# Narrowing the value rows from 32 to 17 floats between the projection and attention stages, with a new scratch layout and smaller value matmuls

A Trainium2 kernel in raw Bass, reviewed for correctness before it was run.

## The reference

~~~python
import numpy as np
import jax
import jax.numpy as jnp
def _softmax(x, axis=-1):
    return jax.nn.softmax(x, axis=axis)
def _gelu(x):
    return jax.nn.gelu(x, approximate=True)
def _silu(x):
    return jax.nn.silu(x)
def _sigmoid(x):
    return jax.nn.sigmoid(x)
def _layernorm(x, axis=-1, eps=1e-05):
    m = jnp.mean(x, axis=axis, keepdims=True)
    v = jnp.var(x, axis=axis, keepdims=True)
    return (x - m) / jnp.sqrt(v + eps)
def _scatter_add(tgt, idx, src, axis=0):
    return tgt.at[idx].add(src)
def _segment_sum(src, seg, n):
    return jax.ops.segment_sum(src, seg, n)
kernel_name = 'mk_hybrid_d1_jaxref_r4_621779'
def setup_inputs(seed: int=0):
    np.random.seed(seed)
    _w = jnp.asarray
    def _L0_attn_a_setup():
        import jax, jax.numpy as jnp
        import numpy as np
        NUM_HEADS = 16
        HIDDEN = 256
        HEAD_DIM = HIDDEN // NUM_HEADS
        GROUP_SIZE = 64
        def _attention(q, k, v, head_dim):
            scores = jnp.einsum('bghqd,bghkd->bghqk', q, k) / head_dim ** 0.5
            w = jax.nn.softmax(scores, axis=-1)
            return jnp.einsum('bghqk,bghkd->bghqd', w, v)
        key = jax.random.key(seed)
        k1, k2, k3 = jax.random.split(key, 3)
        hidden_states = jax.random.normal(k1, (2, 2048, HIDDEN), dtype=jnp.float32)
        w_qkv = jax.random.normal(k2, (3 * HIDDEN, HIDDEN), dtype=jnp.float32) * 0.02
        b_qkv = jax.random.normal(k3, (3 * HIDDEN,), dtype=jnp.float32) * 0.02
        return {'hidden_states': hidden_states, 'w_qkv': w_qkv, 'b_qkv': b_qkv}
    _L0_attn_a_in = _L0_attn_a_setup()
    def _L0_attn_b_setup():
        import jax, jax.numpy as jnp
        import numpy as np
        HIDDEN = 256
        HEADS = 16
        BATCH = 2
        SEQ = 512
        key = jax.random.key(seed)
        k1, k2, k3 = jax.random.split(key, 3)
        x = jax.random.normal(k1, (BATCH, SEQ, HIDDEN), dtype=jnp.float32)
        w_qkv = jax.random.normal(k2, (3 * HIDDEN, HIDDEN), dtype=jnp.float32)
        w_o = jax.random.normal(k3, (HIDDEN, HIDDEN), dtype=jnp.float32)
        return {'x': x, 'w_qkv': w_qkv, 'w_o': w_o}
    _L0_attn_b_in = _L0_attn_b_setup()
    def _L0_ffn_setup():
        import jax, jax.numpy as jnp
        import numpy as np
        key = jax.random.key(seed)
        k1, k2, k3, k4 = jax.random.split(key, 4)
        B, T, M = (4, 512, 256)
        E, F = (16, 1024)
        x = jax.random.normal(k1, (B, T, M), dtype=jnp.float32) * 0.02
        Wg = jax.random.normal(k2, (M, E), dtype=jnp.float32) * 0.02
        w1 = jax.random.normal(k3, (E, M, F), dtype=jnp.float32) * 0.02
        w2 = jax.random.normal(k4, (E, F, M), dtype=jnp.float32) * 0.02
        return {'x': x, 'Wg': Wg, 'w1': w1, 'w2': w2}
    _L0_ffn_in = _L0_ffn_setup()
    _d = {'L0_attn_a_hidden_states': _L0_attn_a_in['hidden_states'], 'L0_attn_a_w_qkv': _L0_attn_a_in['w_qkv'], 'L0_attn_a_b_qkv': _L0_attn_a_in['b_qkv'], 'L0_attn_b_w_qkv': _L0_attn_b_in['w_qkv'], 'L0_attn_b_w_o': _L0_attn_b_in['w_o'], 'L0_ffn_Wg': _L0_ffn_in['Wg'], 'L0_ffn_w1': _L0_ffn_in['w1'], 'L0_ffn_w2': _L0_ffn_in['w2']}
    _x0 = _d['L0_attn_a_hidden_states']
    _d['L0_attn_a_hidden_states'] = jax.random.normal(jax.random.fold_in(jax.random.key(seed), 1), (16, 1024, 256), dtype=_x0.dtype)
    del _x0
    return _d
def reference(L0_attn_a_hidden_states, L0_attn_a_w_qkv, L0_attn_a_b_qkv, L0_attn_b_w_qkv, L0_attn_b_w_o, L0_ffn_Wg, L0_ffn_w1, L0_ffn_w2):
    def _L0_attn_a_ref(hidden_states, w_qkv, b_qkv):
        import jax, jax.numpy as jnp
        import numpy as np
        NUM_HEADS = 16
        HIDDEN = 256
        HEAD_DIM = HIDDEN // NUM_HEADS
        GROUP_SIZE = 64
        def _attention(q, k, v, head_dim):
            scores = jnp.einsum('bghqd,bghkd->bghqk', q, k) / head_dim ** 0.5
            w = jax.nn.softmax(scores, axis=-1)
            return jnp.einsum('bghqk,bghkd->bghqd', w, v)
        b, n, _ = hidden_states.shape
        h, d, G = (NUM_HEADS, HEAD_DIM, GROUP_SIZE)
        ng = n // G
        half = G // 2
        qkv = hidden_states @ w_qkv.T + b_qkv
        qkv = qkv.reshape(b, n, 3, h, d).transpose(2, 0, 3, 1, 4)
        q, k, v = (qkv[0], qkv[1], qkv[2])
        def grp(x):
            return x.reshape(b, h, ng, G, d).transpose(0, 2, 1, 3, 4)
        q, k, v = (grp(q), grp(k), grp(v))
        q1, q2 = (q[:, :, :, :half], q[:, :, :, half:])
        k1, k2 = (k[:, :, :, :half], k[:, :, :, half:])
        v1, v2 = (v[:, :, :, :half], v[:, :, :, half:])
        q2 = jnp.roll(q2, -half, axis=2)
        k2 = jnp.roll(k2, -half, axis=2)
        v2 = jnp.roll(v2, -half, axis=2)
        out1 = _attention(q1, k1, v1, d)
        out2 = _attention(q2, k2, v2, d)
        out = jnp.concatenate([out1, out2], axis=3)
        out = jnp.concatenate([out[:, :, :, :half], jnp.roll(out[:, :, :, half:], half, axis=2)], axis=3)
        out = out.transpose(0, 2, 1, 3, 4).reshape(b, n, h * d)
        return out
    def _L0_attn_b_ref(x, w_qkv, w_o):
        import jax, jax.numpy as jnp
        import numpy as np
        HIDDEN = 256
        HEADS = 16
        BATCH = 2
        SEQ = 512
        b, s, hid = x.shape
        heads = HEADS
        d = hid // heads
        qkv = x @ w_qkv.T * hid ** (-0.5)
        qkv = qkv.reshape(b, s, 3, heads, d)
        q = jnp.transpose(qkv[:, :, 0], (0, 2, 1, 3))
        k = jnp.transpose(qkv[:, :, 1], (0, 2, 1, 3))
        v = jnp.transpose(qkv[:, :, 2], (0, 2, 1, 3))
        scores = jnp.einsum('bhqd,bhkd->bhqk', q, k) * d ** (-0.5)
        attn = jax.nn.softmax(scores, axis=-1) * (s / np.sqrt(s - 1.0))
        out = jnp.einsum('bhqk,bhkd->bhqd', attn, v) * s ** (-0.5)
        out = jnp.transpose(out, (0, 2, 1, 3)).reshape(b, s, hid)
        return out @ w_o.T * hid ** (-0.5)
    def _L0_ffn_ref(x, Wg, w1, w2):
        import jax, jax.numpy as jnp
        import numpy as np
        d = x.shape[-1]
        xr = x.reshape(-1, d)
        S = xr.shape[0]
        E = Wg.shape[1]
        C = (S + E - 1) // E
        gate = jax.nn.softmax(xr @ Wg, axis=-1)
        idx = jnp.argmax(gate, axis=1)
        gates_s = jnp.take_along_axis(gate, idx[:, None], axis=1)[:, 0]
        onehot = jax.nn.one_hot(idx, E, dtype=jnp.int32)
        loc = jnp.sum((jnp.cumsum(onehot, axis=0) - 1) * onehot, axis=1)
        valid = loc < C
        loc_pad = jnp.minimum(loc, C)
        dispatched = jnp.zeros((E, C + 1, d), dtype=x.dtype).at[idx, loc_pad].set(xr)
        dispatched = dispatched[:, :C]
        h = jax.nn.relu(jnp.einsum('ecm,emf->ecf', dispatched, w1))
        expert_out = jnp.einsum('ecf,efm->ecm', h, w2)
        gathered = expert_out[idx, jnp.minimum(loc, C - 1)]
        combined = gathered * (gates_s * valid.astype(x.dtype))[:, None]
        return combined.reshape(x.shape)
    x = L0_attn_a_hidden_states
    x = x + _L0_attn_a_ref(_layernorm(x, axis=-1), L0_attn_a_w_qkv, L0_attn_a_b_qkv)
    x = x + _L0_ffn_ref(_layernorm(x, axis=-1), L0_ffn_Wg, L0_ffn_w1, L0_ffn_w2)
    x = x + _L0_attn_b_ref(_layernorm(x, axis=-1), L0_attn_b_w_qkv, L0_attn_b_w_o)
    x = x + _L0_ffn_ref(_layernorm(x, axis=-1), L0_ffn_Wg, L0_ffn_w1, L0_ffn_w2)
    return x
_drawn_inputs = setup_inputs
def setup_inputs(seed=0):
    import zlib
    import numpy as np
    out = dict(_drawn_inputs(seed))
    spreads = {}
    factors = {}
    for name, (base, spread) in spreads.items():
        noise = np.random.default_rng([zlib.crc32(name.encode()), seed]).standard_normal(out[name].shape)
        drawn = base * np.exp(spread * noise) if base else spread * noise
        out[name] = jnp.asarray(drawn.astype(out[name].dtype))
    for name, factor in factors.items():
        out[name] = (out[name] * factor).astype(out[name].dtype)
    return out
~~~

## The kernel before

This version passed the check below.

Parts that the change does not touch are left out, as marked.

~~~python
from contextlib import ExitStack
import concourse.bass as bass
from concourse import mybir
ALU = mybir.AluOpType
ACT = mybir.ActivationFunctionType
AX_X = mybir.AxisListType.X
F32 = mybir.dt.float32
F32R = mybir.dt.float32r
BF16 = mybir.dt.bfloat16
U32 = mybir.dt.uint32
EPS = 1e-5
def tools(nc, ctx, stage):
    own = []
    def sb(name, shape, dt):
        return ctx.enter_context(nc.sbuf_tensor(f"{stage}_{name}", shape, dt))
    def ps(name, shape):
        return ctx.enter_context(nc.psum_tensor(f"{stage}_{name}", shape, F32))
    def sem(name):
        own.append(nc.alloc_semaphore(f"{stage}_{name}"))
        return own[-1]
    def give_back():
        nc.clear_and_free_semaphores(own)
        nc.all_engine_barrier()
    ctx.callback(give_back)
    return sb, ps, sem
def row(view, g):
    if isinstance(g, int):
        return view[g]
# ... lines 29 to 62 left out
class Shared:
    def __init__(self, nc, ctx):
        self.ident = ctx.enter_context(nc.sbuf_tensor("ident", [128, 128], F32))
        self.eps = ctx.enter_context(nc.sbuf_tensor("eps", [128, 1], F32))
        made = ctx.enter_context(nc.semaphore("shared_made"))
        self.settled = ctx.enter_context(nc.semaphore("shared_settled"))
# ... lines 69 to 79 left out
def window_attention_stage(nc, T, x, wT, bias, att):
    N, D = x.shape
    G = 512
    NG = N // G
    H, HD, W = 16, 16, 32
    NW = G // W
    xg_ = x.rearrange("(g t p) d -> g p t d", t=4, p=128)
    ag = att.rearrange("(g t p) d -> g p t d", t=4, p=128)
    with ExitStack() as ctx:
        sb, ps, sem = tools(nc, ctx, "a")
        X = [sb(f"x{s}", [128, 4, D], F32) for s in range(2)]
        AT = [sb(f"at{s}", [128, 4, D], F32) for s in range(2)]
        XN = [sb(f"xn{s}", [128, 4, D], F32) for s in range(2)]
        xhi = sb("xhi", [128, 2, G], F32R)
        xlo = sb("xlo", [128, 2, G], F32R)
        QT = [sb(f"qT{s}", [128, 2, G], F32) for s in range(2)]
        KT = sb("kT", [128, 2, G], F32)
        KBD = [sb(f"kbd{s}", [128, 2, NW, 8, W], F32) for s in range(2)]
        VA = [sb(f"va{s}", [128, 4, H, 32], F32) for s in range(2)]
        PR = [sb(f"p{s}", [128, H, W], F32) for s in range(2)]
        PC = [sb(f"pc{s}", [128, H, W], F32) for s in range(2)]
        PT = [sb(f"pt{s}", [128, H, 128], F32) for s in range(2)]
        OT = [sb(f"oT{s}", [128, 4, 128], F32) for s in range(2)]
        O = [sb(f"o{s}", [128, H, HD], F32) for s in range(2)]
# ... lines 104 to 132 left out
        PARTS = [(0,), (1, 2), (3, 4), (5, 6, 7)]
        KEYS = [(), (), (0, 5), (5, 8)]
# ... lines 135 to 137 left out
        def _(sp):
# ... lines 139 to 144 left out
            def group(g, s, i):
                if not last_ones(g, 2):
                    sp.wait_ge(xn_ready, g + 1)
                    sp.dma_start(X[s][:], row(xg_, g + 2)).then_inc(x_loaded[s], 16)
                if not (isinstance(g, int) and g == 0):
                    store(g - 1, 1 - s)
            def store(g, s):
                sp.wait_ge(o_used, 4 * g + 4)
                sp.dma_start(row(ag, g), AT[s][:]).then_inc(att_stored[s], 16)
            groups(sp, NG, group)
            store(NG - 1, 1)
# ... lines 156 to 158 left out
        def _(pool):
# ... lines 160 to 166 left out
            for s in range(2):
                nc.gpsimd.memset(PT[s][:], 0.0)
                nc.gpsimd.memset(VA[s][:], 0.0).then_inc(pool_seq, 1)
            pool.wait_ge(pool_seq, 5)
            for s in range(2):
                nc.gpsimd.memset(VA[s][:, :, :, HD:HD + 1], 1.0).then_inc(set_up, 1)
            pool.wait_ge(w_loaded, 48)
            def group(g, s, i):
                for t in range(4):
# ... lines 176 to 178 left out
                    nc.gpsimd.tensor_tensor(AT[s][:, t, :].rearrange("p (a j d) -> p j a d", a=2, d=HD), O[t % 2][:].rearrange("p (j a) d -> p j a d", a=2),
                                            b_v[:].rearrange("p (j a d) -> p j a d", a=2, d=HD), ALU.add).then_inc(o_used, 1)
            groups(pool, NG, group)
        @block.scalar
        def _(act):
            act.wait_ge(set_up, 2)
            def norm_scale(g):
                act.wait_ge(stats_ready, g + 1)
# ... lines 187 to 214 left out
            def exps(n, b):
                act.wait_ge(s_shifted, n + 1)
                nc.scalar.activation(PR[b][:], PR[b][:], ACT.Exp, scale=HD ** -0.5).then_inc(p_ready, 1)
            def spread_weights(n, b):
                act.wait_ge(pc_ready, n + 1)
# ... lines 220 to 224 left out
            def take_values(n, b):
                act.wait_ge(pv_done, n + 1)
                after(act, turned, n - 1)
                nc.scalar.activation(OT[b][:], psO[:], ACT.Copy).then_inc(oT_ready, 1)
            norm_scale(0)
            norm_scale(1)
# ... lines 231 to 276 left out
        def _(dve):
            dve.wait_ge(w_loaded, 48)
            dve.wait_ge(set_up, 2)
            nc.vector.tensor_copy(w_hi[:], w_raw[:]).then_inc(w_hi_ready, 1)
            dve.wait_ge(w_hi_ready, 1)
# ... lines 282 to 330 left out
            def divide(n, b):
                dve.wait_ge(turned, n + 1)
                nc.vector.reciprocal(rden[:].rearrange("p (c h) -> p c h", c=4), psX[:, :, :, HD]).then_inc(rden_ready, 1)
                dve.wait_ge(rden_ready, n + 1)
                after(dve, o_used, n - 1)
                nc.vector.tensor_tensor(O[b][:].rearrange("p (c h) d -> p c h d", c=4), psX[:, :, :, 0:HD],
                                        rden[:].rearrange("p (c h) -> p c h", c=4).unsqueeze(3).broadcast_to([128, 4, 4, HD]), ALU.mult).then_inc(o_ready, 1)
            for g in range(2):
                statistics(g, g, 0)
# ... lines 340 to 446 left out
class Router:
    E = 16
    def __init__(self, nc, ctx, n_tokens):
        self.n_tiles = n_tokens // 128
        self.C = (n_tokens + self.E - 1) // self.E
        self.tokens = ctx.enter_context(nc.sbuf_tensor("route_tokens", [128, self.n_tiles], U32))
def routing_stage(nc, T, R, stage, x, Wg, table, att=None, x_out=None):
    N, D = x.shape
    E, C = R.E, R.C
    TI = 8 if N % 1024 == 0 else 4
    G = 128 * TI
    NG = N // G
    NONE = float(1 << 20)
# ... lines 460 to 464 left out
    with ExitStack() as ctx:
        sb, ps, sem = tools(nc, ctx, stage)
        X = [sb(f"x{s}", [128, TI, D], F32) for s in range(2)]
        XN = [sb(f"xn{s}", [128, TI, D], F32) for s in range(2)]
        xT = [sb(f"xT{s}", [128, 2, G], F32) for s in range(2)]
        if att is not None:
            A = [sb(f"att{s}", [128, 16, TI, 16], F32) for s in range(2)]
            XO = [sb(f"xo{s}", [128, TI, D], F32) for s in range(2)]
            att_loaded, xo_stored = [sem(f"att_loaded{s}") for s in range(2)], [sem(f"xo_stored{s}") for s in range(2)]
            xo_ready = sem("xo_ready")
        else:
            XO = X
# ... lines 477 to 515 left out
        def _(sp):
            sp.dma_start(wg[:], Wg.rearrange("(k p) e -> p k e", p=128)).then_inc(wg_loaded, 16)
            def load(g, s):
                sp.dma_start(X[s][:], row(xg_, g)).then_inc(x_loaded[s], 16)
                if att is not None:
                    for a in range(2):
                        sp.dma_start(A[s][64 * a:64 * a + 64], row(attg, g)[a].rearrange("A c (j d) -> A c j d", d=16)).then_inc(att_loaded[s], 16)
            for g in range(2):
                load(g, g)
            sp.wait_ge(set_up, 1)
            sp.dma_start(table.rearrange("(p n) o -> p n o", p=128), blank[:]).then_inc(table_clear, 16)
            def group(g, s, i):
                if att is not None:
                    sp.wait_ge(xo_ready, TI * g + TI)
                    sp.dma_start(row(xog, g), XO[s][:]).then_inc(xo_stored[s], 16)
                if not (isinstance(g, int) and g + 2 >= NG):
                    sp.wait_ge(xn_ready, g + 1)
# ... lines 533 to 538 left out
        def _(pool):
# ... lines 540 to 547 left out
            nc.gpsimd.affine_select(out=earlier[:], in_=earlier[:], compare_op=ALU.is_ge, fill=0.0, base=-1,
                                    pattern=[[1, 128]], channel_multiplier=-1).then_inc(set_up, 1)
            pool.wait_ge(table_clear, 16)
            def group(g, s, i):
# ... lines 552 to 583 left out
        def _(dve):
            dve.wait_ge(set_up, 1)
            ROUTE_OPS = 9
            seq = Seq(dve, dve_seq, ROUTE_OPS)
# ... lines 588 to 690 left out
        def _(pe):
            pe.wait_ge(wg_loaded, 16)
            pe.wait_ge(set_up, 1)
            def transposes(g, s):
                pe.wait_ge(xn_ready, g + 1)
# ... lines 696 to 708 left out
            def places(g, s):
                pe.wait_ge(onehot_ready, g + 1)
                after(pe, targets_ready, g - 1)
                for t in range(TI):
                    nc.tensor.matmul(psC[s][:, t, :], earlier[:], onehot[s][:, t, :], start=True, stop=False)
                    for before in range(t):
                        nc.tensor.matmul(psC[s][:, t, :], ones[:], onehot[s][:, before, :], start=False, stop=False)
                    last = nc.tensor.matmul(psC[s][:, t, :], ones[:], counted[s][:], start=False, stop=True)
                last.then_inc(places_done, 1)
            transposes(0, 0)
# ... lines 719 to 726 left out
def expert_stage(nc, T, R, stage, x, table, w1, w2):
    N = x.shape[0]
    E, D, F = w1.shape
    C = R.C
    G = 512 if C % 1024 == 0 else C // 2
    TI = G // 128
    NG = E * C // G
    NF = F // 128
    with ExitStack() as ctx:
# ... lines 736 to 739 left out
        XG = [sb(f"xg{q}", [128, TI, D], F32) for q in range(4)]
        XN = sb("xn", [128, TI, D], F32)
# ... lines 742 to 755 left out
        Y = [sb(f"y{s}", [128, TI, D], F32) for s in range(2)]
# ... lines 757 to 767 left out
        def load_weights(sp, e):
            sp.dma_start(w1_raw[:], row(w1.rearrange("e (k p) f -> e p k f", p=128), e)).then_inc(w_loaded, 16)
            sp.dma_start(w2_raw[:], row(w2.rearrange("e (f p) d -> e p f d", p=128), e)).then_inc(w_loaded, 16)
        QUARTERS = [(w1_raw, w1_hi, w1_lo, 0), (w1_raw, w1_hi, w1_lo, 1), (w2_raw, w2_hi, w2_lo, 0), (w2_raw, w2_hi, w2_lo, 1)]
        def quarter(w, part):
# ... lines 773 to 855 left out
        def _(dve):
# ... lines 857 to 929 left out
            add_outputs(NG - 1, 1, E - 1, (NG - 1) % 4)
        @block.tensor
        def _(pe):
            def transposes(g):
                pe.wait_ge(xn_ready, g + 1)
                after(pe, lo_ready, g)
                for t in range(TI):
                    for k in range(2):
                        last = nc.tensor.transpose(psT[:, k, 128 * t:128 * t + 128], XN[:, t, 128 * k:128 * k + 128], T.ident[:])
                last.then_inc(xT_done, 1)
            def up(g, s, e, ws, f):
# ... lines 941 to 966 left out
                        up(g + 1, 1 - s, e + s, ws if s == 0 else 1 - ws, 0)
                    if f == 4 and next_is_there(g):
                        transposes(g + 1)
                    down(g, s, e, ws, f)
            all_groups(pe, group)
def projection_stage(nc, T, stage, x, wT, qk, v):
    N, D = x.shape
    G = 512
    NG = N // G
    H, HD = 16, 16
    xg_ = x.rearrange("(g t p) d -> g p t d", t=4, p=128)
    qkb = qk.rearrange("r (b h) d n -> b r (h d) n", h=H)
    vb = v.rearrange("(b h) p k w -> b p h k w", h=H)
    with ExitStack() as ctx:
        sb, ps, sem = tools(nc, ctx, stage)
        X = [sb(f"x{s}", [128, 4, D], F32) for s in range(2)]
        XN = [sb(f"xn{s}", [128, 4, D], F32) for s in range(2)]
        xhi = [sb(f"xhi{s}", [128, 2, G], F32R) for s in range(2)]
        xlo = [sb(f"xlo{s}", [128, 2, G], F32R) for s in range(2)]
        QKH = [sb(f"qkh{s}", [128, 4, G], F32R) for s in range(2)]
        QKL = [sb(f"qkl{s}", [128, 4, G], F32R) for s in range(2)]
        VA = [sb(f"va{s}", [128, H, 4, 32], F32) for s in range(2)]
        stats = sb("stats", [128, 4, 6], F32)
        mv = sb("mv", [128, 4, 2], F32)
        std = sb("std", [128, 4], F32)
        rstd = sb("rstd", [128, 4], F32)
        w_raw = sb("w_raw", [128, 2, 3 * D], F32)
        w_hi = sb("w_hi", [128, 2, 3 * D], F32R)
        w_lo = sb("w_lo", [128, 2, 3 * D], F32R)
        psT = ps("psT", [128, 2, G])
        psQ = [ps(f"psQ{s}", [128, G]) for s in range(2)]
        psV = [ps(f"psV{s}", [128, 2, D]) for s in range(2)]
        w_loaded, w_hi_ready, w_ready, set_up = sem("w_loaded"), sem("w_hi_ready"), sem("w_ready"), sem("set_up")
        x_loaded, qkv_stored = [sem(f"x_loaded{s}") for s in range(2)], [sem(f"qkv_stored{s}") for s in range(2)]
        stats_ready, std_ready, xn_ready = sem("stats_ready"), sem("std_ready"), sem("xn_ready")
        xT_done, hi_ready, lo_ready = sem("xT_done"), sem("hi_ready"), sem("lo_ready")
# ... lines 1003 to 1008 left out
        def _(sp):
            sp.dma_start(w_raw[:], wT.rearrange("(k p) n -> p k n", p=128)).then_inc(w_loaded, 16)
            for g in range(2):
                sp.dma_start(X[g][:], xg_[g]).then_inc(x_loaded[g], 16)
            def store_qkv(g, s, i):
                half = slice(G * s, G * s + G)
                sp.wait_ge(qk_lo_ready, 4 * g + 4)
                for part in range(2):
                    cs = slice(2 * part, 2 * part + 2)
                    for r, buf in ((2 * part, QKH), (2 * part + 1, QKL)):
                        sp.dma_start(row(qkb, i)[r, :, half].rearrange("(c p) n -> p c n", p=128), buf[s][:, cs, :].bitcast(F32)).then_inc(qkv_stored[s], 16)
                sp.wait_ge(v_ready, 2 * g + 2)
                sp.dma_start(row(vb, i)[:, :, 4 * s:4 * s + 4, :], VA[s][:]).then_inc(qkv_stored[s], 16)
            def group(g, s, i):
                if next_is_there(g, 2):
                    sp.wait_ge(xn_ready, g + 1)
                    sp.dma_start(X[s][:], row(xg_, g + 2)).then_inc(x_loaded[s], 16)
                if not (isinstance(g, int) and g == 0):
                    store_qkv(g - 1, 1 - s, i if s == 1 else i - 1)
            groups(sp, NG, group)
            store_qkv(NG - 1, 1, NG // 2 - 1)
            for s in range(2):
                sp.wait_ge(qkv_stored[s], 80 * (NG // 2))
        @block.gpsimd
        def _(pool):
            for s in range(2):
                nc.gpsimd.memset(VA[s][:], 0.0).then_inc(set_up, 1)
            pool.wait_ge(set_up, 2)
            for s in range(2):
                nc.gpsimd.memset(VA[s][:, :, :, HD:HD + 1], 1.0).then_inc(set_up, 1)
        @block.scalar
        def _(act):
            act.wait_ge(set_up, 4)
            def deviation(g):
                act.wait_ge(stats_ready, g + 1)
                nc.scalar.activation(std[:], mv[:, :, 1], ACT.Sqrt, bias=T.eps[:]).then_inc(std_ready, 1)
            def split_hi(g, s):
                act.wait_ge(xT_done, g + 1)
                after(act, v_done, 2 * g - 2)
                nc.scalar.activation(xhi[s][:], psT[:], ACT.Copy).then_inc(hi_ready, 1)
            deviation(0)
            split_hi(0, 0)
            deviation(1)
            def group(g, s, i):
                after(act, qkv_stored[s], 80 * i)
                for c in range(4):
                    act.wait_ge(qk_done, 4 * g + c + 1)
# ... lines 1056 to 1058 left out
                for c in range(2):
                    act.wait_ge(v_done, 2 * g + c + 1)
                    nc.scalar.activation(VA[s][:, :, 2 * c:2 * c + 2, 0:HD].rearrange("p h t d -> p t h d"),
                                         psV[c][:].rearrange("p t (h d) -> p t h d", h=H), ACT.Copy, scale=D ** -0.5).then_inc(v_ready, 1)
                if next_is_there(g, 2):
# ... lines 1064 to 1066 left out
        def _(dve):
# ... lines 1068 to 1116 left out
            groups(dve, NG, group)
        @block.tensor
        def _(pe):
            pe.wait_ge(w_ready, 1)
            def transposes(g, s):
                pe.wait_ge(xn_ready, g + 1)
                after(pe, lo_ready, g)
                for t in range(4):
                    for k in range(2):
                        last = nc.tensor.transpose(psT[:, k, 128 * t:128 * t + 128], XN[s][:, t, 128 * k:128 * k + 128], T.ident[:])
                last.then_inc(xT_done, 1)
            transposes(0, 0)
# ... lines 1129 to 1144 left out
def attention_stage(nc, T, stage, x, qk, v, woT, out):
    N, D = x.shape
    S = 1024
    B = N // S
    H, HD = 16, 16
    PB = H // 2
    NP = B * PB
    KC = S // 128
    QROW, MROW = 48, 50
    NG = 21
    OUT_SCALE = S / float(S - 1) ** 0.5 * S ** -0.5 * D ** -0.5
    xb = x.rearrange("(b q c p) d -> b c q p d", q=4, c=2, p=128)
    ob = out.rearrange("(b q c p) d -> b c q p d", q=4, c=2, p=128)
    qkp = qk.rearrange("r (u x) d n -> u x r d n", x=2)
    vp = v.rearrange("(u x) p k w -> u p x k w", x=2)
    with ExitStack() as ctx:
        sb, ps, sem = tools(nc, ctx, stage)
        Q = [sb(f"q{j}", [128, S], F32R) for j in range(4)]
        K = [sb(f"k{j}", [128, S], F32R) for j in range(4)]
        V = [sb(f"v{j}", [128, 2, KC, 32], F32) for j in range(4)]
        P = sb("p", [128, 4 * KC, 512], F32)
        best = [sb(f"best{s}", [128, 2, 2, KC], F32) for s in range(2)]
        mx = [sb(f"mx{s}", [128, 2 * KC], F32) for s in range(2)]
        nm = [sb(f"nm{s}", [2 * KC, 128], F32) for s in range(2)]
        nm_hi = [sb(f"nm_hi{s}", [2 * KC, 128], F32R) for s in range(2)]
        nm_lo = [sb(f"nm_lo{s}", [2 * KC, 128], F32R) for s in range(2)]
        OT = sb("oT", [128, 512], F32)
        rden = sb("rden", [128, 2, KC], F32)
        O = sb("o", [128, KC, D], F32)
        oT = [sb(f"ofT{s}", [128, 256], F32) for s in range(2)]
        oT_hi = sb("oT_hi", [128, 2, S], F32R)
        oT_lo = sb("oT_lo", [128, 2, S], F32R)
        X = [sb(f"x{r}", [128, D], F32) for r in range(4)]
        Y = [sb(f"y{r}", [128, D], F32) for r in range(4)]
# ... lines 1179 to 1182 left out
        psE = ps("psE", [128, 3, 512])
        psO = ps("psO", [128, 512])
        w_loaded, w_hi_ready, w_ready, ones_ready = sem("w_loaded"), sem("w_hi_ready"), sem("w_ready"), sem("ones_ready")
        qkv_loaded = [sem(f"qkv_loaded{j}") for j in range(4)]
        max_loaded = [sem(f"max_loaded{j}") for j in range(4)]
        x_loaded = [sem(f"x_loaded{r}") for r in range(4)]
        y_stored = [sem(f"y_stored{r}") for r in range(4)]
        m_done, m_taken, mx_ready, mT_done = sem("m_done"), sem("m_taken"), sem("mx_ready"), sem("mT_done")
        nm_ready, nm_hi_ready, nm_lo_ready = sem("nm_ready"), sem("nm_hi_ready"), sem("nm_lo_ready")
        e_done, p_ready, pv_done = sem("e_done"), sem("p_ready"), sem("pv_done")
        oT_ready, t_done, o_ready, rden_ready = sem("oT_ready"), sem("t_done"), sem("o_ready"), sem("rden_ready")
        xo_done, xo_taken, xo_hi_ready, xo_lo_ready = sem("xo_done"), sem("xo_taken"), sem("xo_hi_ready"), sem("xo_lo_ready")
        wo_done, y_scaled, y_ready = sem("wo_done"), sem("y_scaled"), sem("y_ready")
        block = ctx.enter_context(nc.Block())
        GROUPS = [(3 * g // 2, 2) if g % 2 == 0 else ((3 * g + 1) // 2, 1) for g in range(NG)]
        HOLDS = [next(g for g in range(NG) if GROUPS[g][0] + GROUPS[g][1] > u) for u in range(4 * KC)]
        LEAD = 6
        OUT_AT, MAX_AT, VALUES_AT, NORM_AT = 9, 13, 4, 5
        def there(p, end=NP):
            return not (isinstance(p, int) and p >= end)
        def first(p):
            return isinstance(p, int) and p <= 0
        def batches(pair):
            for b in range(B):
                for pb in range(PB):
                    pair(b * PB + pb, pb, b)
        def ahead(pp, pb, i):
            return (pp + 1, (pb + 1) % 4, i + LEAD) if i < KC - LEAD else (pp + 2, (pb + 2) % 4, i + LEAD - KC)
        def turn_of(pp, pb, b, n):
            return b * 2 + (pb + n) // 4
        def turned_unit(pp, pb):
            return pp - 4, (pb + 4) % 8 // 4, pb % 4
        def out_unit(pp, pb, b):
            return pp - 9, (b - 1, pb - 1) if pb > 0 else (b - 2, PB - 1)
        def has_turned(pp):
            return not (isinstance(pp, int) and pp < 4)
        def has_out(pp):
            return not (isinstance(pp, int) and pp < 9)
        @block.sync
        def _(sp):
            def load_pair(pp, j):
                for a in range(2):
                    r = 64 * a
                    sp.dma_start(Q[j][r:r + 32, :].bitcast(F32), row(qkp, pp)[a, 0:2]).then_inc(qkv_loaded[j], 16)
                    sp.dma_start(Q[j][r + 32:r + 48, :].bitcast(F32), row(qkp, pp)[a, 0]).then_inc(qkv_loaded[j], 16)
                    sp.dma_start(K[j][r:r + 16, :].bitcast(F32), row(qkp, pp)[a, 2]).then_inc(qkv_loaded[j], 16)
                    sp.dma_start(K[j][r + 16:r + 48, :].bitcast(F32), row(qkp, pp)[a, 2:4]).then_inc(qkv_loaded[j], 16)
                sp.dma_start(V[j][:], row(vp, pp)).then_inc(qkv_loaded[j], 16)
            def load_max(pp, j):
                sp.wait_ge(nm_lo_ready, pp + 1)
                for a in range(2):
                    r = 64 * a + QROW
                    sp.dma_start(Q[j][r:r + 1, :].bitcast(F32), nm_hi[j % 2][KC * a:KC * a + KC, :].bitcast(F32)).then_inc(max_loaded[j], 16)
                    sp.dma_start(Q[j][r + 1:r + 2, :].bitcast(F32), nm_lo[j % 2][KC * a:KC * a + KC, :].bitcast(F32)).then_inc(max_loaded[j], 16)
            def load_x(b, n):
                sp.dma_start(X[n % 4][:], row(xb, b)[n // 4, n % 4]).then_inc(x_loaded[n % 4], 16)
            def store_out(u, b, n):
                sp.wait_ge(y_ready, u + 1)
                T.settle(sp)
                sp.dma_start(row(ob, b)[n // 4, n % 4], Y[n % 4][:]).then_inc(y_stored[n % 4], 16)
                if n < 4:
                    load_x(b, n + 4)
# ... lines 1245 to 1253 left out
            def pair(pp, pb, b):
                if there(pp + 3):
                    after(sp, e_done, pp * NG)
                    T.settle(sp)
                    after(sp, pv_done, pp * KC)
                    T.settle(sp)
                    load_pair(pp + 3, (pb + 3) % 4)
# ... lines 1261 to 1265 left out
            batches(pair)
            store_out(NP - 9, B - 2, PB - 1)
            for n in range(PB):
                store_out(PB * B - PB + n, B - 1, n)
            for r in range(4):
                sp.wait_ge(y_stored[r], 32 * B)
        @block.gpsimd
        def _(pool):
# ... lines 1274 to 1285 left out
            def split_out(u, slot, k, m, b):
                span = slice(256 * m, 256 * m + 256)
                pool.wait_ge(xo_taken, u + 1)
                T.settle(pool)
                after(pool, wo_done, PB * (b - 1) + 2 * m + 2)
                T.settle(pool)
                nc.gpsimd.tensor_copy(oT_hi[:, k, span], oT[slot][:]).then_inc(xo_hi_ready, 1)
# ... lines 1293 to 1312 left out
            for m in range(4):
                split_out(NP - 4 + m, m % 2, 1, m, B - 1)
            add_x(NP - 9, B - 2, PB - 1)
            for n in range(PB):
                add_x(PB * B - PB + n, B - 1, n)
        @block.scalar
        def _(act):
            act.wait_ge(w_loaded, 16)
            nc.scalar.activation(w_hi[:], w_raw[:], ACT.Copy).then_inc(w_hi_ready, 1)
            def take_max(p, j):
                act.wait_ge(mT_done, p + 1)
                after(act, nm_lo_ready, p - 1)
                nc.scalar.activation(nm[j % 2][:], psE[0:2 * KC, 2, 0:128], ACT.Copy, scale=-1.0).then_inc(nm_ready, 1)
            def exps(pp, g):
                u, n = GROUPS[g]
                act.wait_ge(e_done, NG * pp + g + 1)
                if (u + n - 1) % 4 < n:
                    after(act, pv_done, KC * (pp - 1) + (u + n - 1) // 4 + 1)
                src = psE[:, 0:2, :] if n == 2 else psE[:, 2:3, :]
                nc.scalar.activation(P[:, u:u + n, :], src, ACT.Exp, scale=HD ** -0.5).then_inc(p_ready, 1)
            def take_values(p):
                act.wait_ge(pv_done, KC * p + KC)
                after(act, t_done, p)
                nc.scalar.activation(OT[:], psO[:], ACT.Copy).then_inc(oT_ready, 1)
            def take_out(u, slot, bank):
                act.wait_ge(xo_done, u + 1)
# ... lines 1339 to 1359 left out
            for m in range(4):
                take_out(NP - 4 + m, m % 2, psM[m // 2][:, m % 2, :])
            scale_y(NP - 9, B - 2, PB - 1, psE[:, 0, :])
            for n in range(PB):
                scale_y(PB * B - PB + n, B - 1, n, psE[:, (n + 1) % 3, :])
        @block.vector
        def _(dve):
            def maximum(mp, j, qt, h):
                dve.wait_ge(m_done, 16 * mp + 2 * qt + h + 1)
                nc.vector.reduce_max(best[j % 2][:, h, :, qt], psM[h][:], AX_X).then_inc(m_taken, 1)
                if qt == KC - 1 and h == 1:
                    dve.wait_ge(m_taken, 16 * mp + 16)
                    after(dve, mT_done, mp - 1)
                    nc.vector.tensor_tensor(mx[j % 2][:], best[j % 2][:, 0].rearrange("p a q -> p (a q)"),
                                            best[j % 2][:, 1].rearrange("p a q -> p (a q)"), ALU.max).then_inc(mx_ready, 1)
            def normalise(p, pb, b):
                dve.wait_ge(t_done, p + 1)
                tv = psO[:].rearrange("p (a t w) -> p a t w", a=2, t=KC)
                nc.vector.reciprocal(rden[:], tv[:, :, :, HD]).then_inc(rden_ready, 1)
                dve.wait_ge(rden_ready, p + 1)
                if pb % 4 == 0:
                    after(dve, xo_taken, PB * b + pb - 4)
                nc.vector.tensor_tensor(O[:, :, 32 * pb:32 * pb + 32].rearrange("p t (a d) -> p a t d", a=2), tv[:, :, :, 0:HD],
                                        rden[:].unsqueeze(3).broadcast_to([128, 2, KC, HD]), ALU.mult).then_inc(o_ready, 1)
            for m in range(2 * (KC + LEAD)):
                maximum(m // 16, m // 16, m % 16 // 2, m % 2)
            dve.wait_ge(w_hi_ready, 1)
            nc.vector.tensor_tensor(w_lo[:], w_raw[:], w_hi[:].bitcast(F32), ALU.subtract).then_inc(w_ready, 1)
            def pair(pp, pb, b):
                for i in range(KC):
                    mp, j, qt = ahead(pp, pb, i)
                    for h in range(2):
                        if there(mp):
                            maximum(mp, j, qt, h)
                        if 2 * i + h == NORM_AT and not first(pp):
                            normalise(pp - 1, (pb - 1) % PB, b if pb > 0 else b - 1)
            batches(pair)
            normalise(NP - 1, PB - 1, B - 1)
        @block.tensor
        def _(pe):
            def scores_by_query(mp, j, turn, qt, h, lead=0):
                if qt == 0 and h == 0:
                    pe.wait_ge(qkv_loaded[j], (turn + 1) * 144)
                after(pe, m_taken, 16 * mp + 2 * qt + h - 1)
                for a in (lead, 1 - lead):
                    r = slice(64 * a, 64 * a + QROW)
                    last = nc.tensor.matmul(psM[h][:, a, :], Q[j][r, 128 * qt:128 * qt + 128], K[j][r, 512 * h:512 * h + 512],
                                            start=True, stop=True)
                last.then_inc(m_done, 1)
            def max_rows(p, j):
                pe.wait_ge(mx_ready, p + 1)
                nc.tensor.transpose(psE[0:2 * KC, 2, 0:128], mx[j % 2][:], T.ident[:]).then_inc(mT_done, 1)
            def scores_by_key(pp, j, turn, g):
                u0, n = GROUPS[g]
# ... lines 1414 to 1416 left out
                for u in range(u0, u0 + n):
                    kc, half, a = u // 4, u // 2 % 2, u % 2
                    r = slice(64 * a, 64 * a + MROW)
                    last = nc.tensor.matmul(psE[:, u - u0 if n == 2 else 2, :], K[j][r, 128 * kc:128 * kc + 128],
                                            Q[j][r, 512 * half:512 * half + 512], start=True, stop=True)
                last.then_inc(e_done, 1)
            def values(pp, j, kc):
                pe.wait_ge(p_ready, NG * pp + HOLDS[4 * kc + 3] + 1)
                if kc == 0:
                    after(pe, o_ready, pp)
                for a in range(2):
                    for q in range(4):
                        last = nc.tensor.matmul(psO[32 * q:32 * q + 32, 256 * a:256 * a + 256], V[j][:, a, kc, :],
                                                P[:, 4 * kc + 2 * (q // 2) + a, 256 * (q % 2):256 * (q % 2) + 256],
                                                start=kc == 0 and a == 0, stop=kc == KC - 1, skip_group_check=True)
                last.then_inc(pv_done, 1)
            def turn_values(p):
                pe.wait_ge(oT_ready, p + 1)
                for c in range(4):
                    last = nc.tensor.transpose(psO[:, 128 * c:128 * c + 128], OT[:, 128 * c:128 * c + 128], T.ident[:])
                last.then_inc(t_done, 1)
            def turn_out(k, m, needed, bank):
                pe.wait_ge(o_ready, needed)
                for t in range(2):
                    last = nc.tensor.transpose(bank[:, 128 + 128 * t:256 + 128 * t], O[:, 2 * m + t, 128 * k:128 * k + 128], T.ident[:])
                last.then_inc(xo_done, 1)
            def project_out(b, n, bank):
                if b == 0 and n == 0:
                    pe.wait_ge(w_ready, 1)
                pe.wait_ge(xo_lo_ready, PB * b + 5 + n // 2)
                tok = slice(128 * n, 128 * n + 128)
                three_pass(nc, bank[:, 0:256], [(oT_hi[:, k, tok], oT_lo[:, k, tok], w_hi[:, k, :], w_lo[:, k, :])
                                                for k in range(2)]).then_inc(wo_done, 1)
            for m in range(2 * (KC + LEAD)):
                scores_by_query(m // 16, m // 16, 0, m % 16 // 2, m % 2)
                if m == 20:
                    max_rows(0, 0)
            pe.wait_ge(nm_ready, 1)
            def pair(pp, pb, b):
                def query(m, g):
                    mp, mj, qt = ahead(pp, pb, m // 2)
                    if there(mp):
                        scores_by_query(mp, mj, turn_of(pp, pb, b, 1 if m // 2 < KC - LEAD else 2), qt, m % 2,
                                        (GROUPS[g][0] + GROUPS[g][1]) % 2)
                def key(g):
                    if g == OUT_AT and has_out(pp):
                        pe.wait_ge(y_scaled, pp - 8)
                    if g == MAX_AT and there(pp + 1):
                        pe.wait_ge(nm_ready, pp + 2)
                    if g == MAX_AT and has_turned(pp):
                        pe.wait_ge(xo_taken, pp - 3)
                    scores_by_key(pp, pb % 4, turn_of(pp, pb, b, 0), g)
                def last_values(kc):
                    if not first(pp):
                        values(pp - 1, (pb - 1) % 4, kc)
                def output():
                    if has_out(pp):
# ... lines 1474 to 1476 left out
                def turns():
                    pe.wait_ge(p_ready, NG * pp + MAX_AT - 1)
                    if has_turned(pp):
                        u, k, m = turned_unit(pp, pb)
                        turn_out(k, m, PB * b + 4 if pb >= 4 else PB * b, psE[:, 2, :])
                    if there(pp + 1):
                        max_rows(pp + 1, (pb + 1) % 4)
# ... lines 1484 to 1494 left out
            batches(pair)
            for kc in range(6, KC):
                values(NP - 1, (NP - 1) % 4, kc)
            turn_values(NP - 1)
            pe.wait_ge(m_taken, 16 * NP)
            pe.wait_ge(p_ready, NG * NP)
            for m in range(4):
                turn_out(1, m, NP, psM[m // 2][:, m % 2, :])
            project_out(B - 2, PB - 1, psE[:, 0, :])
            for n in range(PB):
                pe.wait_ge(y_scaled, max(0, PB * B - PB + n - 2))
                project_out(B - 1, n, psE[:, (n + 1) % 3, :])
def hybrid_kernel(nc, x, wqkv_aT, bqkv_a, wqkv_bT, woT, wg, w1, w2, out):
    N, D = x.shape
    H, S = 16, 1024
    NH = N // S * H
    def scratch(name, shape, dt=F32):
        return nc.dram_tensor(f"scratch_{name}", shape, dt, kind="Internal").ap()
    att, x1 = scratch("att", [N, D]), scratch("x1", [N, D])
    qk, v = scratch("qk", [4, NH, 16, S]), scratch("v", [NH, 128, S // 128, 32])
    with ExitStack() as ctx:
        T = Shared(nc, ctx)
        R = Router(nc, ctx, N)
        table = scratch("table", [R.E * R.C, 2], U32)
        window_attention_stage(nc, T, x, wqkv_aT, bqkv_a, att)
        routing_stage(nc, T, R, "r1", x, wg, table, att, x1)
        expert_stage(nc, T, R, "e1", x1, table, w1, w2)
        projection_stage(nc, T, "cp", x1, wqkv_bT, qk, v)
        attention_stage(nc, T, "at", x1, qk, v, woT, out)
        routing_stage(nc, T, R, "r2", out, wg, table)
        expert_stage(nc, T, R, "e2", out, table, w1, w2)
def kernel(L0_attn_a_hidden_states, L0_attn_a_w_qkv, L0_attn_a_b_qkv, L0_attn_b_w_qkv, L0_attn_b_w_o, L0_ffn_Wg,
# ... lines 1527 to 1542 left out
    args = [nc.dram_tensor(f"in_{n}", a.shape, mybir.dt.from_np(a.dtype), kind="ExternalInput").ap() for n, a in arrays.items()]
    out = nc.dram_tensor("out_x", arrays["x"].shape, F32, kind="ExternalOutput").ap()
# ... lines 1545 to 1548 left out
~~~

## The change

Each value row held 16 head dimensions, a one for the softmax denominator, and 15 padding zeros that were stored, loaded and multiplied. The change keeps only `HD + 1` columns. The DRAM scratch becomes `[N // S, 128, 2, H, 4, 17]`, so a projection store is contiguous per partition and an attention load reads 544-byte runs. The value matmuls write 17 of each 32 PSUM rows, and `psO` is zeroed once because the copy into `OT` still reads all 128 rows.

~~~diff
--- before.py
+++ after.py
@@ -975,18 +975,18 @@
     NG = N // G
     H, HD = 16, 16
     xg_ = x.rearrange("(g t p) d -> g p t d", t=4, p=128)
     qkb = qk.rearrange("r (b h) d n -> b r (h d) n", h=H)
-    vb = v.rearrange("(b h) p k w -> b p h k w", h=H)
+    vb = v.rearrange("b p s h k w -> s b p h k w")
     with ExitStack() as ctx:
         sb, ps, sem = tools(nc, ctx, stage)
         X = [sb(f"x{s}", [128, 4, D], F32) for s in range(2)]
         XN = [sb(f"xn{s}", [128, 4, D], F32) for s in range(2)]
         xhi = [sb(f"xhi{s}", [128, 2, G], F32R) for s in range(2)]
         xlo = [sb(f"xlo{s}", [128, 2, G], F32R) for s in range(2)]
         QKH = [sb(f"qkh{s}", [128, 4, G], F32R) for s in range(2)]
         QKL = [sb(f"qkl{s}", [128, 4, G], F32R) for s in range(2)]
-        VA = [sb(f"va{s}", [128, H, 4, 32], F32) for s in range(2)]
+        VA = [sb(f"va{s}", [128, H, 4, HD + 1], F32) for s in range(2)]
         stats = sb("stats", [128, 4, 6], F32)
         mv = sb("mv", [128, 4, 2], F32)
         std = sb("std", [128, 4], F32)
         rstd = sb("rstd", [128, 4], F32)
@@ -1017,9 +1017,9 @@
                     cs = slice(2 * part, 2 * part + 2)
                     for r, buf in ((2 * part, QKH), (2 * part + 1, QKL)):
                         sp.dma_start(row(qkb, i)[r, :, half].rearrange("(c p) n -> p c n", p=128), buf[s][:, cs, :].bitcast(F32)).then_inc(qkv_stored[s], 16)
                 sp.wait_ge(v_ready, 2 * g + 2)
-                sp.dma_start(row(vb, i)[:, :, 4 * s:4 * s + 4, :], VA[s][:]).then_inc(qkv_stored[s], 16)
+                sp.dma_start(row(vb[s], i), VA[s][:]).then_inc(qkv_stored[s], 16)
             def group(g, s, i):
                 if next_is_there(g, 2):
                     sp.wait_ge(xn_ready, g + 1)
                     sp.dma_start(X[s][:], row(xg_, g + 2)).then_inc(x_loaded[s], 16)
@@ -1031,15 +1031,12 @@
                 sp.wait_ge(qkv_stored[s], 80 * (NG // 2))
         @block.gpsimd
         def _(pool):
             for s in range(2):
-                nc.gpsimd.memset(VA[s][:], 0.0).then_inc(set_up, 1)
-            pool.wait_ge(set_up, 2)
-            for s in range(2):
                 nc.gpsimd.memset(VA[s][:, :, :, HD:HD + 1], 1.0).then_inc(set_up, 1)
         @block.scalar
         def _(act):
-            act.wait_ge(set_up, 4)
+            act.wait_ge(set_up, 2)
             def deviation(g):
                 act.wait_ge(stats_ready, g + 1)
                 nc.scalar.activation(std[:], mv[:, :, 1], ACT.Sqrt, bias=T.eps[:]).then_inc(std_ready, 1)
             def split_hi(g, s):
@@ -1155,14 +1152,14 @@
     OUT_SCALE = S / float(S - 1) ** 0.5 * S ** -0.5 * D ** -0.5
     xb = x.rearrange("(b q c p) d -> b c q p d", q=4, c=2, p=128)
     ob = out.rearrange("(b q c p) d -> b c q p d", q=4, c=2, p=128)
     qkp = qk.rearrange("r (u x) d n -> u x r d n", x=2)
-    vp = v.rearrange("(u x) p k w -> u p x k w", x=2)
+    vp = v.rearrange("b p s (u x) k w -> u b p s (x k w)", x=2)
     with ExitStack() as ctx:
         sb, ps, sem = tools(nc, ctx, stage)
         Q = [sb(f"q{j}", [128, S], F32R) for j in range(4)]
         K = [sb(f"k{j}", [128, S], F32R) for j in range(4)]
-        V = [sb(f"v{j}", [128, 2, KC, 32], F32) for j in range(4)]
+        V = [sb(f"v{j}", [128, 2, 2, KC // 2, HD + 1], F32) for j in range(4)]
         P = sb("p", [128, 4 * KC, 512], F32)
         best = [sb(f"best{s}", [128, 2, 2, KC], F32) for s in range(2)]
         mx = [sb(f"mx{s}", [128, 2 * KC], F32) for s in range(2)]
         nm = [sb(f"nm{s}", [2 * KC, 128], F32) for s in range(2)]
@@ -1191,8 +1188,9 @@
         nm_ready, nm_hi_ready, nm_lo_ready = sem("nm_ready"), sem("nm_hi_ready"), sem("nm_lo_ready")
         e_done, p_ready, pv_done = sem("e_done"), sem("p_ready"), sem("pv_done")
         oT_ready, t_done, o_ready, rden_ready = sem("oT_ready"), sem("t_done"), sem("o_ready"), sem("rden_ready")
         xo_done, xo_taken, xo_hi_ready, xo_lo_ready = sem("xo_done"), sem("xo_taken"), sem("xo_hi_ready"), sem("xo_lo_ready")
+        values_clear = sem("values_clear")
         wo_done, y_scaled, y_ready = sem("wo_done"), sem("y_scaled"), sem("y_ready")
         block = ctx.enter_context(nc.Block())
         GROUPS = [(3 * g // 2, 2) if g % 2 == 0 else ((3 * g + 1) // 2, 1) for g in range(NG)]
         HOLDS = [next(g for g in range(NG) if GROUPS[g][0] + GROUPS[g][1] > u) for u in range(4 * KC)]
@@ -1226,9 +1224,9 @@
                     sp.dma_start(Q[j][r:r + 32, :].bitcast(F32), row(qkp, pp)[a, 0:2]).then_inc(qkv_loaded[j], 16)
                     sp.dma_start(Q[j][r + 32:r + 48, :].bitcast(F32), row(qkp, pp)[a, 0]).then_inc(qkv_loaded[j], 16)
                     sp.dma_start(K[j][r:r + 16, :].bitcast(F32), row(qkp, pp)[a, 2]).then_inc(qkv_loaded[j], 16)
                     sp.dma_start(K[j][r + 16:r + 48, :].bitcast(F32), row(qkp, pp)[a, 2:4]).then_inc(qkv_loaded[j], 16)
-                sp.dma_start(V[j][:], row(vp, pp)).then_inc(qkv_loaded[j], 16)
+                sp.dma_start(V[j][:].rearrange("p s x k w -> p s (x k w)"), vp[pp % PB, pp // PB]).then_inc(qkv_loaded[j], 16)
             def load_max(pp, j):
                 sp.wait_ge(nm_lo_ready, pp + 1)
                 for a in range(2):
                     r = 64 * a + QROW
@@ -1380,8 +1378,9 @@
                 if pb % 4 == 0:
                     after(dve, xo_taken, PB * b + pb - 4)
                 nc.vector.tensor_tensor(O[:, :, 32 * pb:32 * pb + 32].rearrange("p t (a d) -> p a t d", a=2), tv[:, :, :, 0:HD],
                                         rden[:].unsqueeze(3).broadcast_to([128, 2, KC, HD]), ALU.mult).then_inc(o_ready, 1)
+            nc.vector.memset(psO[:], 0.0).then_inc(values_clear, 1)
             for m in range(2 * (KC + LEAD)):
                 maximum(m // 16, m // 16, m % 16 // 2, m % 2)
             dve.wait_ge(w_hi_ready, 1)
             nc.vector.tensor_tensor(w_lo[:], w_raw[:], w_hi[:].bitcast(F32), ALU.subtract).then_inc(w_ready, 1)
@@ -1425,9 +1424,9 @@
                 if kc == 0:
                     after(pe, o_ready, pp)
                 for a in range(2):
                     for q in range(4):
-                        last = nc.tensor.matmul(psO[32 * q:32 * q + 32, 256 * a:256 * a + 256], V[j][:, a, kc, :],
+                        last = nc.tensor.matmul(psO[32 * q:32 * q + HD + 1, 256 * a:256 * a + 256], V[j][:, kc // 4, a, kc % 4, :],
                                                 P[:, 4 * kc + 2 * (q // 2) + a, 256 * (q % 2):256 * (q % 2) + 256],
                                                 start=kc == 0 and a == 0, stop=kc == KC - 1, skip_group_check=True)
                 last.then_inc(pv_done, 1)
             def turn_values(p):
@@ -1451,8 +1450,9 @@
                 scores_by_query(m // 16, m // 16, 0, m % 16 // 2, m % 2)
                 if m == 20:
                     max_rows(0, 0)
             pe.wait_ge(nm_ready, 1)
+            pe.wait_ge(values_clear, 1)
             def pair(pp, pb, b):
                 def query(m, g):
                     mp, mj, qt = ahead(pp, pb, m // 2)
                     if there(mp):
@@ -1510,9 +1510,9 @@
     NH = N // S * H
     def scratch(name, shape, dt=F32):
         return nc.dram_tensor(f"scratch_{name}", shape, dt, kind="Internal").ap()
     att, x1 = scratch("att", [N, D]), scratch("x1", [N, D])
-    qk, v = scratch("qk", [4, NH, 16, S]), scratch("v", [NH, 128, S // 128, 32])
+    qk, v = scratch("qk", [4, NH, 16, S]), scratch("v", [N // S, 128, 2, H, 4, 17])
     with ExitStack() as ctx:
         T = Shared(nc, ctx)
         R = Router(nc, ctx, N)
         table = scratch("table", [R.E * R.C, 2], U32)
~~~

## The check

The check is the build for the chip, then a run in the instruction-level simulator with its race detector on. The run must end, and the outputs must be finite and agree with the reference within bounds. The ways it can end:

A. it passes
B. a data race: two accesses to the same memory (SBUF, PSUM or DRAM) that nothing orders, a PSUM bank conflict among them
C. a semaphore race: a wait that different increments can meet, or an increment or clear that is not ordered with a wait and can change what the wait sees
D. deadlock or hang: instructions wait on each other for ever, whether the build finds the cycle, the simulator stops, or the run times out
E. NaN or inf turns up in an output or on the way
F. wrong values: finite, but they differ from the reference by more than the check allows
G. a read of memory that was never written or still holds another tile's data, or an access out of bounds
H. the build refuses the kernel: no space, an operand or instruction that the hardware rules do not allow, or a check of the builder such as low-precision accumulation
I. the chip stops the program with an error

## The review, before the run

**Unwritten rows of `psO` (least trusted).** `values` now writes `psO[32 * q:32 * q + HD + 1, ...]`, while `take_values` still copies `psO[:]`. Rows 17 to 31 of each quadrant need finite contents, because that copy reads all 128 rows.
- For pair 0 they come from `nc.vector.memset(psO[:], 0.0)`.
- For later pairs they hold what `turn_values` of the pair before left, since its four transposes fill the whole bank.
- That residue is old values and denominators, moved but never summed, so it stays finite and does not grow.
- It lands in columns `w` 17 to 31 of `tv`. `normalise` reads only `0:HD` and `HD`.

**Ordering on `psO`.** The chain is memset, `values_clear`, `pe.wait_ge(values_clear, 1)` ahead of every `values` call, `pv_done`, the ACT copy, `oT_ready`, the transposes, `t_done`, DVE, `o_ready`, and the next `values`. Rows 17 to 31 follow the same chain transitively. `psO` is [128, 512] fp32, a bank to itself, so the memset shares none with the early score matmuls. The stage-end barrier covers the earlier stage's use of that bank.

**Written bits.** Each quadrant's first matmul has `start=kc == 0 and a == 0`. The `a == 1` matmul then finds clear bits on the same 17 rows and overwrites; later `kc` accumulate. The Trainium skill's PSUM page says a start clears bits, not data, and that a quadrant's inactive partitions keep their data. The untouched rows therefore remain readable. The transposes into shared banks already rely on cleared bits leaving data intact.

**Matmul shape.** The stationary operand `V[j][:, kc // 4, a, kc % 4, :]` is [128, 17] and the output has 17 rows starting at 0, 32, 64 or 96, inside one column tile. Both operands are plain F32. Slices start at multiples of 68 bytes, which are 4-byte aligned. An odd column count is new here, leaving a small build risk.

**Indices.**
- Store: `vb[s]` selects the half-sequence and `row(..., i)` the batch. Source and destination are both [128, 16, 4, 17].
- Load: the old flat pair index was `b * 8 + h // 2`, so `vp[pp % PB, pp // PB]` in order `u b` is correct. `batches` is a Python loop, so `pp` is an int.
- `(x k w)` merges because the strides are 68, 17 and 1. Both sides are [128, 2, 136].
- Key chunk `kc` equals `4 * s + t`, matching `kc // 4` and `kc % 4`.
- `row` on a view with a nonzero offset is new, and its dynamic branch is not shown. It should carry the offset as ordinary slicing does.

**Initialisation of `VA`.** Column 16 is set by the memset. Columns 0 to 15 of all four tiles come from the two ACT copies (`2 * c:2 * c + 2`). No element is left unwritten, so all of scratch `v` is defined. ACT never overwrites column 16, so one memset lasts every trip.

**Counts.**
- `set_up` now gets two increments, and ACT waits for 2. The old 4 appears nowhere in the visible code. The hidden projection DVE body has no evident reason to wait on it, as ACT writes `VA`.
- Pool's memset reaches the SP store through `set_up` and then `v_ready`.
- `qkv_stored` still gets five DMAs, 80 per group.
- `qkv_loaded` still gets nine, 144 per turn.
- `values_clear` has one increment and one wait, and is released with `own`.

**Reuse.** `after(act, qkv_stored[s], 80 * i)` still protects `VA`. `after(sp, pv_done, pp * KC)` still protects `V[(pp + 3) % 4]`, last read by pair `pp - 1`.

**Space and numerics.** SBUF use shrinks. The products that reach the output are the same as before.

Chances: A 89, B 2, C 1, D 2, E 1, F 1, G 1, H 3, I 0.

Forecast: A

## The result

The version passed the check. It also gave the right result on a Trainium2 chip.

## An earlier try

An earlier version of this change read memory that it had not written, or went out of bounds:

~~~text
RuntimeError: Attempt to read data for psum tensor at_psO (id: 26) accessed memory that's potentially conflicting with
  - e1_psE1 (line 17, 
~~~

From that version to this one:

~~~diff
--- before.py
+++ after.py
@@ -1183,18 +1183,19 @@
         qkv_loaded = [sem(f"qkv_loaded{j}") for j in range(4)]
         max_loaded = [sem(f"max_loaded{j}") for j in range(4)]
         x_loaded = [sem(f"x_loaded{r}") for r in range(4)]
         y_stored = [sem(f"y_stored{r}") for r in range(4)]
         m_done, m_taken, mx_ready, mT_done = sem("m_done"), sem("m_taken"), sem("mx_ready"), sem("mT_done")
         nm_ready, nm_hi_ready, nm_lo_ready = sem("nm_ready"), sem("nm_hi_ready"), sem("nm_lo_ready")
         e_done, p_ready, pv_done = sem("e_done"), sem("p_ready"), sem("pv_done")
         oT_ready, t_done, o_ready, rden_ready = sem("oT_ready"), sem("t_done"), sem("o_ready"), sem("rden_ready")
         xo_done, xo_taken, xo_hi_ready, xo_lo_ready = sem("xo_done"), sem("xo_taken"), sem("xo_hi_ready"), sem("xo_lo_ready")
+        values_clear = sem("values_clear")
         wo_done, y_scaled, y_ready = sem("wo_done"), sem("y_scaled"), sem("y_ready")
         block = ctx.enter_context(nc.Block())
         GROUPS = [(3 * g // 2, 2) if g % 2 == 0 else ((3 * g + 1) // 2, 1) for g in range(NG)]
         HOLDS = [next(g for g in range(NG) if GROUPS[g][0] + GROUPS[g][1] > u) for u in range(4 * KC)]
         LEAD = 6
         OUT_AT, MAX_AT, VALUES_AT, NORM_AT = 9, 13, 4, 5
         def there(p, end=NP):
             return not (isinstance(p, int) and p >= end)
         def first(p):
@@ -1372,18 +1373,19 @@
             def normalise(p, pb, b):
                 dve.wait_ge(t_done, p + 1)
                 tv = psO[:].rearrange("p (a t w) -> p a t w", a=2, t=KC)
                 nc.vector.reciprocal(rden[:], tv[:, :, :, HD]).then_inc(rden_ready, 1)
                 dve.wait_ge(rden_ready, p + 1)
                 if pb % 4 == 0:
                     after(dve, xo_taken, PB * b + pb - 4)
                 nc.vector.tensor_tensor(O[:, :, 32 * pb:32 * pb + 32].rearrange("p t (a d) -> p a t d", a=2), tv[:, :, :, 0:HD],
                                         rden[:].unsqueeze(3).broadcast_to([128, 2, KC, HD]), ALU.mult).then_inc(o_ready, 1)
+            nc.vector.memset(psO[:], 0.0).then_inc(values_clear, 1)
             for m in range(2 * (KC + LEAD)):
                 maximum(m // 16, m // 16, m % 16 // 2, m % 2)
             dve.wait_ge(w_hi_ready, 1)
             nc.vector.tensor_tensor(w_lo[:], w_raw[:], w_hi[:].bitcast(F32), ALU.subtract).then_inc(w_ready, 1)
             def pair(pp, pb, b):
                 for i in range(KC):
                     mp, j, qt = ahead(pp, pb, i)
                     for h in range(2):
                         if there(mp):
@@ -1443,18 +1445,19 @@
                 pe.wait_ge(xo_lo_ready, PB * b + 5 + n // 2)
                 tok = slice(128 * n, 128 * n + 128)
                 three_pass(nc, bank[:, 0:256], [(oT_hi[:, k, tok], oT_lo[:, k, tok], w_hi[:, k, :], w_lo[:, k, :])
                                                 for k in range(2)]).then_inc(wo_done, 1)
             for m in range(2 * (KC + LEAD)):
                 scores_by_query(m // 16, m // 16, 0, m % 16 // 2, m % 2)
                 if m == 20:
                     max_rows(0, 0)
             pe.wait_ge(nm_ready, 1)
+            pe.wait_ge(values_clear, 1)
             def pair(pp, pb, b):
                 def query(m, g):
                     mp, mj, qt = ahead(pp, pb, m // 2)
                     if there(mp):
                         scores_by_query(mp, mj, turn_of(pp, pb, b, 1 if m // 2 < KC - LEAD else 2), qt, m % 2,
                                         (GROUPS[g][0] + GROUPS[g][1]) % 2)
                 def key(g):
                     if g == OUT_AT and has_out(pp):
                         pe.wait_ge(y_scaled, pp - 8)
~~~

## Which parts matter

Each of these was run through the same check:

- the change without its part at lines 1021 to 1037 (from `sp.dma_start(row(vb, i)[:, :, 4 * s:4 * s + 4, :], VA[s][:]).then_inc(`) of the kernel before: was refused by the build ("AssertionError: in_.size() = 139264, out.size() = 557056 in_.shape = (128, 16, 4, 17), out.shape = (16, 128, 4, 4, 17) /   line 1028, in _: groups(sp, NG, group) /   line 38, in groups: body(g, g % 2, g // 2)")
- the change without its part at lines 1041 to 1159 (from `act.wait_ge(set_up, 4)`) of the kernel before: was refused by the build ("ValueError: Input dims and shape must have the same length. input_dims = [["u", "x"], ["p"], ["k"], ["w"]], input_shape = [16, 128, 2, 16, 4, 17] /   line 1545, in kernel: hybrid_kernel(nc, *args, out) /   line 1523, in hybrid_kernel: attention_stage(nc, T, "at", x1, qk, v, woT, out)")
- the change without its part at lines 1230 to 1384 (from `sp.dma_start(V[j][:], row(vp, pp)).then_inc(qkv_loaded[j], 16)`) of the kernel before: was refused by the build ("AssertionError: in_.size() = 557056, out.size() = 34816 in_.shape = (16, 128, 2, 136), out.shape = (128, 2, 2, 4, 17) /   line 1522, in hybrid_kernel: attention_stage(nc, T, "at", x1, qk, v, woT, out) /   line 1219, in attention_stage: @block.sync")

## Why

**Rows 17 to 31 of each quadrant of `psO`.** The value matmuls now write `psO[32 * q:32 * q + HD + 1, ...]`, which is 17 of every 32 rows. `take_values` still copies `psO[:]`, all 128 rows. The earlier try differs from this version in three lines only: the semaphore `values_clear`, the memset and the wait. It stopped on a read of `at_psO` whose bytes were "potentially conflicting with" `e1_psE1`, a tensor of an earlier stage.

The printed message does not name the instruction. The printed code leaves one candidate, the copy of pair 0. The other reader, `normalise`, comes after `turn_values`, whose four transposes write the whole bank. With `nc.vector.memset(psO[:], 0.0)` the rows belong to `psO` before anything reads them, and the check passes.

**Later pairs need no second memset.** After pair 0 the 15 rows hold what `turn_values` left there: finite attention sums, denominators and older residue. The next transposes carry them into columns 17 to 31 of each 32-wide block of `tv`. `normalise` reads only `tv[:, :, :, HD]` and `tv[:, :, :, 0:HD]`. Columns 17 to 31 are not read there, so the residue does not reach `O`.

**Order of memset and matmuls.** The memset is DVE's first instruction in this stage and has no wait before it. PE passes `pe.wait_ge(values_clear, 1)` before the first `pair`, so before any `values`. From there the chain is `pv_done`, the copy, `oT_ready`, the transposes, `t_done`, `normalise`, `o_ready`, then the next `values`.

Whether the wait is strictly needed was not run alone. `nm_ready` already descends from a later DVE instruction through `mx_ready` and `mT_done`.

**Accumulation.** Among the value matmuls only `kc == 0 and a == 0` starts, once per quadrant and pair. The `a == 1` matmul covers the same 17 rows and other columns; it finds the bits clear and overwrites. The Trainium skill's page on PSUM says that a start clears bits and not data, so the idle rows keep readable contents.

**Layout.** Scratch, store view, store, load view, load and both tiles must change together. The three runs with a part left out show this for the store, the load view and the load:
- The old store sends a tile of 139264 elements to a destination of 557056.
- The old load view names four dimensions for a shape of six.
- The old load offers 557056 elements to a tile of 34816.

A shape check need not catch swapped indices. `vp[pp % PB, pp // PB]` is right because the old pair number was `b * PB + u`. `V[j][:, kc // 4, a, kc % 4, :]` is right because key chunk `kc` is chunk `kc % 4` of half `kc // 4`. Writing `vp[pp // PB, pp % PB]` would be out of range once `pp // PB` reaches 8, since the batch count is 16 and that axis has 8 entries (not run).

**Setup counts.** Two memsets now increment `set_up`, and ACT waits for 2. Keeping 4 would leave ACT waiting for increments that no visible line supplies (not run). The part that holds this line was left out together with the load view, so the build refused it first. Column 16 is set once, and ACT writes only columns `0:HD`.

**Not settled.** Every left-out part ended at the build, so none of them tests the memset, the wait or the `set_up` count by itself. The earlier try tests the three `values_clear` lines together. No run shows what the change does to speed.

## On a chip

The version also gave the right result on a Trainium2 chip, so correctness is not left open for that run. That result does not show whether the 15 idle rows of a written quadrant keep their data on silicon, since `normalise` does not read the columns they end in; the Trainium skill's page on PSUM says they do, with their bits set. No timing is shown.

## The review in hindsight

The forecast was right, and the review put its least trust in the place where the earlier try had failed. The deciding step was: "For pair 0 they come from `nc.vector.memset(psO[:], 0.0)`." It compared the 17 rows written with the 128 rows read, separated the first pair from the later ones, and then followed the residue to columns that `normalise` does not read.

The index step also held. It rebuilt the old pair number as `b * 8 + h // 2` and matched it to the `u b` order of the new view, which the shape assertions of the build would not have checked by themselves.

One reason was incomplete. The review wanted the rows finite because `take_values` reads all 128 of them. The earlier try shows a stricter demand: the simulator refuses the read while the bytes still belong to an earlier stage's tensor; its message names that tensor and says nothing of values.

## What to carry to other kernels

When a matmul is narrowed to fewer output rows, list every reader of that PSUM tensor and compare the rows it reads with the rows now written, for the first trip and for later trips separately. Here a full-width copy behind matmuls that write 17 of every 32 rows was refused until the whole bank was written once beforehand. Then follow what the idle rows hold on later trips up to the slice that drops it. When a scratch layout changes, rederive each index by hand: the build caught the mismatched sizes here, but a size check can miss two axes taken in the wrong order.
